# A change to a kernel

A Trainium2 kernel in Tile. Each change is traced through the code before it is run; then its result is given, and at the end why.

## The inputs

From the reference program:

~~~python
kernel_name = 'mk_gnn_resnorm_d1_gnn_r8_658456'
_drawn_inputs = setup_inputs
def setup_inputs(seed: int=0):
    np.random.seed(seed)
    _w = jnp.asarray
    def _rec_inputs():
        import jax
        import jax.numpy as jnp
        _gk = jax.random.key(seed)
        x = -0.0005121 + 1.001 * jax.random.normal(jax.random.fold_in(_gk, 1), (12500, 64), jnp.float32)
        src = jax.random.randint(jax.random.fold_in(_gk, 2), (400000,), 0, 12500, jnp.int32)
        dst = jnp.minimum((12500 * jax.random.uniform(jax.random.fold_in(_gk, 3), (400000,)) ** 2.0).astype(jnp.int32), 99999)
        _o = jnp.argsort(dst, stable=True)
        src = src[_o]
        dst = dst[_o]
        edge_attr_64 = -9.77346e-05 + 0.999888 * jax.random.normal(jax.random.fold_in(_gk, 12), (400000, 64), jnp.float32)
        return (x, src, dst, edge_attr_64)
    x, src, dst, edge_attr_64 = _rec_inputs()
    def _L0_gnn_setup():
        import jax, jax.numpy as jnp
        import numpy as np
        N_NODES = 6250
        N_EDGES = 100000
        NDIM_IN = 64
        EDIM = 64
        NDIM_OUT = 64
        key = jax.random.key(seed)
        ks = jax.random.split(key, 8)
        def xav(k, shape):
            fan_in, fan_out = (shape[0], shape[-1])
            std = np.sqrt(2.0) * np.sqrt(2.0 / (fan_in + fan_out))
            return jax.random.normal(k, shape, dtype=jnp.float32) * std
        return {'nfeats': jax.random.normal(ks[0], (N_NODES, NDIM_IN), dtype=jnp.float32), 'efeats': jax.random.normal(ks[1], (N_EDGES, EDIM), dtype=jnp.float32), 'W_ne': xav(ks[2], (NDIM_IN + EDIM, NDIM_OUT)), 'W_attn': xav(ks[3], (2 * NDIM_IN + EDIM, 1)), 'b_attn': jnp.zeros((1,), dtype=jnp.float32), 'W_out': xav(ks[4], (NDIM_IN + NDIM_OUT, NDIM_OUT)), 'src': jax.random.randint(ks[5], (N_EDGES,), 0, N_NODES, dtype=jnp.int64 if jax.config.jax_enable_x64 else jnp.int32), 'dst': jax.random.randint(ks[6], (N_EDGES,), 0, N_NODES, dtype=jnp.int64 if jax.config.jax_enable_x64 else jnp.int32)}
    _L0_gnn_all = _L0_gnn_setup()
    _L0_gnn_in = {k: v for k, v in _L0_gnn_all.items() if k in ('W_ne', 'W_attn', 'b_attn', 'W_out')}
    del _L0_gnn_all
    return {'x': x, 'src': src, 'dst': dst, 'edge_attr_64': edge_attr_64, 'L0_gnn_W_ne': _L0_gnn_in['W_ne'], 'L0_gnn_W_attn': _L0_gnn_in['W_attn'], 'L0_gnn_b_attn': _L0_gnn_in['b_attn'], 'L0_gnn_W_out': _L0_gnn_in['W_out']}
def setup_inputs(seed=0):
    import zlib
    import numpy as np
    out = dict(_drawn_inputs(seed))
    spreads = {}
    factors = {}
    for name, (base, spread) in spreads.items():
        noise = np.random.default_rng([zlib.crc32(name.encode()), seed]).standard_normal(out[name].shape)
        drawn = base * np.exp(spread * noise) if base else spread * noise
        out[name] = jnp.asarray(drawn.astype(out[name].dtype))
    for name, factor in factors.items():
        out[name] = (out[name] * factor).astype(out[name].dtype)
    return out
~~~

## The kernel

This version passes the check below. Parts that the changes do not touch are left out, as marked.

~~~python
from contextlib import ExitStack, nullcontext
import concourse.bass as bass
import concourse.tile as tile
from concourse import mybir
from concourse.bass import ds
from concourse.masks import make_identity
from concourse._compat import with_exitstack
F32 = mybir.dt.float32
I32 = mybir.dt.int32
AF = mybir.ActivationFunctionType
OP = mybir.AluOpType
AX = mybir.AxisListType
P = 128
T = 4
# ... lines 15 to 23 left out
BIG = 5
LOWS = 6
# ... lines 26 to 30 left out
ZB = 9
ROUNDS = (10, 9, 10, 5, 15, 14, 9, 9, 8, 12, 9, 10, 7, 11, 8)
DB = len(ROUNDS)
LOOKS = ((146, 5),)
EACHS = ((94, 5), (138, 4))
EACH = max(n for _, n in LOOKS + EACHS)
CHUNKS = ((34, 1), (15, 1), (10, 1), (9, 3), (8, 1), (4, 1), (7, 1), (3, 1), (6, 1), (4, 1), (6, 1), (3, 1), (4, 2), (3, 1))
NODS = ((14, 2), (34, 3), (63, 4), (89, 5), (108, 6), (138, 7), (146, 8))
FIT = 5
# ... lines 40 to 46 left out
NBC = 4
# ... lines 48 to 55 left out
def sorted_path(ctx, tc, x, dst, idx, edge, w_ne, w_attn, b_attn, w_out, out, flag):
    nc = tc.nc
    N, D = x.shape
    E = edge.shape[0]
    NB = (N + P - 1) // P
    NFULL = N // P
# ... lines 62 to 67 left out
    const = ctx.enter_context(tc.tile_pool(name="const", bufs=1))
# ... lines 69 to 120 left out
    ends_of, pens_of, line = strip[0:1], strip[32:33], strip[64:65]
# ... lines 122 to 169 left out
    feats = loop.enter_context(tc.tile_pool(name="feats", bufs=ZB))
    tiny = loop.enter_context(tc.tile_pool(name="tiny", bufs=2))
    psum = loop.enter_context(tc.tile_pool(name="psum", bufs=2, space=bass.MemoryType.PSUM))
    def cut(bank, *widths):
        at, out_ = 0, []
# ... lines 175 to 180 left out
    slots, count_, alpha, win, ysum = cut(fixed, S, P, T * BG, SG * S, SG * T)
# ... lines 182 to 193 left out
    pps = psum.tile([P, 512], F32, name="pps", bufs=1)
# ... lines 195 to 208 left out
        at = 0
# ... lines 210 to 215 left out
        assert max(n for _, n in NODS) <= FIT + 3
# ... lines 217 to 318 left out
    def scores(g0, n, zx, drel, b0, plain):
# ... lines 320 to 325 left out
        pr = feats.tile([P, EACH, T, D], F32, name="pr", bufs=1)
# ... lines 327 to 339 left out
        at = pr[:, :, :, 0:Sk]
# ... lines 341 to 348 left out
        of = edge[g0 * GE:(g0 + n) * GE, :]
# ... lines 350 to 371 left out
    def big():
        return work.tile([P, P, T], F32, name="big", bufs=BIG)
# ... lines 374 to 376 left out
        nc.scalar.activation(flat_, row, AF.Square, bias=p_col)
# ... lines 378 to 380 left out
        return psum.tile([P, SG, P], F32, name="pg", bufs=4).rearrange("p a b -> p (a b)")
# ... lines 382 to 386 left out
    def look_rows(g0, n, loads):
        ed, wrow = loads
        many = nodes_of(g0)
        assert many == nodes_of(g0 + n - 1)
        pr = feats.tile([P, EACH, T, D], F32, name="pr", bufs=1)
        total = tiny.tile([P, 2, EACH, T], F32, name="total")[:, :, 0:n]
        nc.vector.tensor_tensor(pr[:, 0:n], ed[:, 0:n], w_edge.unsqueeze(1).to_broadcast([P, n, T, D]), op=OP.mult)
        nc.vector.tensor_reduce(total[:, 0], pr[:, 0:n], axis=AX.X, op=OP.add)
        at = pr[:, 0].rearrange("p t f -> p (t f)")[:, 0:n * T * many].rearrange("p (g t n) -> p g t n", g=n, n=many)
# ... lines 396 to 399 left out
        nc.vector.tensor_reduce(total[:, 1], at, axis=AX.X, op=OP.add)
        y0 = kept_at(g0)
        nc.vector.tensor_tensor(y_dense[:, :, y0:y0 + n].rearrange("p t g -> p g t"), total[:, 0], total[:, 1], op=OP.add)
    def look_scores(g, found):
        pr = feats.tile([P, EACH, T, D], F32, name="pr", bufs=1)
        hits = pr.rearrange("p g t f -> p (g t f)")[:, 0:T * NB].rearrange("p (t h) -> p t h", t=T)
# ... lines 406 to 408 left out
        picked = tiny.tile([P, T], F32, name="picked")
        nc.vector.tensor_reduce(picked, hits, axis=AX.X, op=OP.add)
        y = y_dense[:, :, kept_at(g)]
        nc.vector.tensor_tensor(y, y, picked, op=OP.add)
    def count_steps(g):
        wide = NB * min(FIT, nodes_of(g))
        more = max(0, nodes_of(g) - FIT) * NB
        assert more <= 2 * NB
        to = psum.tile([P, SG, P], F32, name="pg", bufs=4).rearrange("p a b -> p (a b)")[:, 0:wide]
        lows = []
        for t0 in range(0, T, T // 2):
            ts = range(t0, t0 + T // 2)
            highs = []
            for t in ts:
                hi = big().rearrange("l p t -> l (p t)")[:, 0:wide]
                nc.scalar.activation(hi, places[:, 0:wide], AF.Square, bias=place[:, t, g:g + 1])
                nc.scalar.activation(hi, hi, AF.Relu, scale=-1.0, bias=1.0)
                lows.append(work.tile([P, P], F32, name="lows", bufs=LOWS))
                nc.vector.tensor_scalar(lows[t], count_, low[:, t, g:g + 1], kept[:, t, kept_at(g):kept_at(g) + 1],
                                        op0=OP.is_equal, op1=OP.mult)
                highs.append(hi)
            for t, hi in zip(ts, highs):
                mm(to, lows[t], hi, start=(t == 0), stop=(t == T - 1))
            if more:
                hi = big().rearrange("l p t -> l (p t)")[:, 0:len(ts) * more].rearrange("l (t h) -> l t h", h=more)
                for i, t in enumerate(ts):
                    nc.scalar.activation(hi[:, i], places[:, wide:wide + more], AF.Square, bias=place[:, t, g:g + 1])
                nc.scalar.activation(hi, hi, AF.Relu, scale=-1.0, bias=1.0)
                for i, t in enumerate(ts):
                    mm(more_nodes[g % 2][:, 0:more], lows[t], hi[:, i], start=(t == 0), stop=(t == T - 1), skip_group_check=True)
# ... lines 439 to 449 left out
    def dense_sum(g, to):
# ... lines 451 to 454 left out
        at = counts[:, :, ds(vs[0], n)]
        nc.vector.tensor_tensor(at, at, to.rearrange("p (h n) -> p h n", n=n), op=OP.add)
        more = nodes_of(g) - FIT
        if more > 0:
            at = counts[:, :, ds(vs[0] + FIT, more)]
            nc.vector.tensor_tensor(at, at, more_nodes[g % 2][:, 0:more * NB].rearrange("p (j h) -> p h j", h=NB), op=OP.add)
# ... lines 461 to 464 left out
        at = counts[:, :, ds(vs[0], 1)]
        nc.vector.tensor_scalar(at, at, fac, None, op0=OP.mult)
    def dense_weights(g0, n):
        many = nodes_of(g0)
        w = tiny.tile([P, WD], F32, name="wd", bufs=1)[:, 0:T * EACH * many]
# ... lines 470 to 476 left out
    def late_weights():
        many = nodes_of(DC)
        assert many == nodes_of(DG - 1) and LATER <= ROUNDS[-1] == DG - DC
        w = tiny.tile([P, WD], F32, name="wd", bufs=1)[:, 0:LATER * T * many]
# ... lines 481 to 487 left out
    def late_products(g0, n, zx, w):
        many = nodes_of(DC)
        pg = psum.tile([P, SG, P], F32, name="pg", bufs=4)[:, 0:n, 0:many]
        for g in range(n):
            for t in range(T):
                mm(pg[:, g, :], zx[:, g, t, 1:EW + D], w[:, g0 - DC + g, t, :],
                                 start=(t == 0), stop=(t == T - 1))
        return g0, n, pg
    def late_sums(g0, n, pg):
        _, vs = nc.values_load_multi_w_load_instructions(
            dn[0:1, g0:g0 + n], engines=(EngineType.DVE,), min_val=0, max_val=DN - 1,
            skip_runtime_bounds_check_because=within)
        for g in range(n):
            at = accd[:, ds(vs[g], nodes_of(DC))]
            nc.vector.tensor_tensor(at, at, pg[:, g, :], op=OP.add)
# ... lines 503 to 507 left out
    def edge_products(g0, n, ep, w, bank_):
# ... lines 509 to 511 left out
        for h in range(0, n, 2):
            of = flat_[:, h * T * D:min(h + 2, EACH) * T * D]
# ... lines 514 to 532 left out
    def node_pick(g0, pairs):
        pr = feats.tile([P, EACH, T, D], F32, name="pr", bufs=1)
        mine = pr[:, 0]
        nc.vector.tensor_tensor(mine, pairs[:, 0:HC * D].rearrange("p (h f) -> p h f", f=D),
                                own.unsqueeze(2).to_broadcast([P, HC, D]), op=OP.mult)
        sums_ = work.tile([P, D], F32, name="sums_", bufs=1)
        nc.vector.tensor_reduce(sums_, mine.rearrange("p h f -> p f h"), axis=AX.X, op=OP.add)
# ... lines 540 to 547 left out
        at = accd[0:D, ds(node_of(g0), ND)]
        nc.vector.tensor_tensor(at, at, z, op=OP.add)
# ... lines 550 to 562 left out
    def neighbours(k, d=None):
# ... lines 564 to 569 left out
        rows_ = [(0, g0, n)] if d is None else [(0, g0, n), (DO, begins[d], ROUNDS[d])]
# ... lines 571 to 583 left out
    def between(k):
# ... lines 585 to 587 left out
        nfar = tiny.tile([P, 1], F32, name="nfar")
# ... lines 589 to 591 left out
        same = rows.tile([P, P + 1], F32, name="same", bufs=2)
        nc.scalar.activation(same, step, AF.Relu, bias=1.0)
# ... lines 594 to 602 left out
    def lines_of(step, same, pen):
        rw = tiny.tile([1, 4, P], F32, name="rw", bufs=1)
# ... lines 605 to 607 left out
    def softmax(k, about, carry, d=None, carry_d=None):
        G = sizes[k]
        first = carry is None
# ... lines 611 to 613 left out
        end_d = at_d + HQ * (0 if d is None else ROUNDS[d])
        assert d is None or G == BS
        step, same, pen = about[0:3]
# ... lines 617 to 625 left out
        if carry_d is not None:
            nc.scalar.activation(top[:, at_d:at_d + 1], carry_d[0], AF.Copy)
        elif d is not None:
# ... lines 629 to 653 left out
        if d is not None:
            nc.vector.tensor_tensor_scan(top[:, at_d + 1:end_d + 1], rw[:, 0, of_d], ends[:, 0, of_d],
                                         top[:, at_d:at_d + 1] if carry_d is not None else FLOOR, OP.add, OP.max)
# ... lines 657 to 666 left out
        if meets:
            less = tiny.tile([1, 2], F32, name="over")
# ... lines 669 to 671 left out
        for i, came in ((0, carry), (at_d, carry_d)):
            if came is not None:
                over = tiny.tile([1, 2], F32, name="over")
# ... lines 675 to 686 left out
        if d is not None:
            nc.vector.tensor_tensor_scan(rts[:, of_d][:, ::-1], rw[:, 3, of_d][:, ::-1], ends[:, 1, of_d][:, ::-1],
                                         rts[:, end_d:end_d + 1] if meets else 0.0, OP.mult, OP.add)
            nc.vector.tensor_tensor_scan(den[:, at_d + 1:end_d + 1], rw[:, 2, of_d], ends[:, 0, of_d],
                                         den[:, at_d:at_d + 1] if carry_d is not None else 0.0, OP.mult, OP.add)
# ... lines 692 to 702 left out
        for c, (i, came) in enumerate(((0, carry), (at_d, carry_d))):
            if came is None:
                facs.append(None)
# ... lines 706 to 708 left out
            part = tiny.tile([1, 1], F32, name="part")
            nc.vector.reciprocal(part, both_)
            keep = tiny.tile([1, 1], F32, name="keep")
            nc.scalar.activation(keep, part, AF.Copy, scale=den[:, i:i + 1])
            facs.append(ini[:, 2 + 2 * c:3 + 2 * c])
# ... lines 714 to 717 left out
        if meets:
            share_ = tiny.tile([1, 4], F32, name="share_")
# ... lines 720 to 728 left out
    def weights(g0, n, hot, b0):
# ... lines 730 to 732 left out
        w = work.tile([P, SG, T, S], F32, name="w", bufs=4)[:, :, :, 0:Sk]
# ... lines 734 to 739 left out
        return psum.tile([P, SG, P], F32, name="pg", bufs=4)[:, :, 0:widths[k]]
    def products(k, pg, zx, w, groups, r=P, n=None):
# ... lines 742 to 753 left out
    def add_in(g0, n, pg, b0, fac):
# ... lines 755 to 758 left out
        for g in range(n):
            if g == 0 and fac is not None:
# ... lines 761 to 767 left out
    before = ExitStack()
    pre = before.enter_context(tc.tile_pool(name="pre", bufs=2))
# ... lines 770 to 785 left out
    for c0 in range(0, NB, CB):
        c1 = min(c0 + CB, NB)
        f1 = min(c1, NFULL)
        xt = xall[:, c0:c1, :]
        if c1 > NFULL:
            nc.vector.memset(xt[:, NFULL - c0:NB - c0, :], 0.0)
            nc.sync.dma_start(out=xt[0:TAIL, NFULL - c0, 1:EW], in_=x[NFULL * P:N, :])
# ... lines 793 to 796 left out
        xts.append(xt)
# ... lines 798 to 802 left out
    for a, b in halves:
        ids.append(pre.tile([P, P, 2 * T], I32, name=f"ids{a}", bufs=1)[0:b - a])
# ... lines 805 to 815 left out
    with before:
        def window(k):
            nc.gpsimd.indirect_dma_start(
                out=wks[k], out_offset=None, in_=sdflat.rearrange("(r s) -> r s", s=S),
                in_offset=bass.IndirectOffsetOnAxis(ap=d0p[:, k:k + 1], axis=1))
        def dots(c0, c1, by, to):
# ... lines 822 to 825 left out
            nc.vector.tensor_reduce(to, prod[:, :n, :], axis=AX.X, op=OP.add)
# ... lines 827 to 834 left out
        with tc.manual_schedule(engines={EngineType.DVE, EngineType.Pool, EngineType.Activation, EngineType.PE, EngineType.SP}):
# ... lines 836 to 840 left out
            psd = psum.tile([P, SG, P], F32, name="pg", bufs=4)[0:NB, 0, :]
# ... lines 842 to 854 left out
            pwt = psum.tile([P, SG, P], F32, name="pg", bufs=4)
# ... lines 856 to 869 left out
                pb = psum.tile([P, SG, P], F32, name="pg", bufs=4).rearrange("p k n -> p (k n)")
# ... lines 871 to 885 left out
            nc.vector.tensor_reduce(fars[0:1, NK + len(spans):NK + len(spans) + 1], over_, axis=AX.X, op=OP.max)
# ... lines 887 to 912 left out
    work = loop.enter_context(tc.tile_pool(name="work", bufs=2))
# ... lines 914 to 919 left out
    def raised():
        worst = tiny.tile([P, 4], F32, name="worst")
        bad = tiny.tile([P, 4], F32, name="bad")
        for i, (col, op) in enumerate(((fars, OP.max), (ups, OP.max), (lates, OP.max), (earlies, OP.min))):
            nc.vector.tensor_reduce(worst[:, i:i + 1], col, axis=AX.X, op=op)
        nc.vector.tensor_scalar(bad[:, 0:3], worst[:, 0:3], 0.0, None, op0=OP.is_gt)
        nc.vector.tensor_scalar(bad[:, 3:4], worst[:, 3:4], 0.0, None, op0=OP.is_lt)
        pbad = psum.tile([P, SG, P], F32, name="pg", bufs=4)[0:1, 0, 0:4]
        mm(pbad, ones_col, bad, start=True, stop=True)
        some = tiny.tile([1, 1], F32, name="some")
        nc.vector.tensor_reduce(some, pbad, axis=AX.X, op=OP.max)
        nc.vector.tensor_scalar(some, some, 1.0, None, op0=OP.min)
        nc.vector.tensor_copy(flag, some)
    def size_of(c0):
        return min(NBC, NB - c0)
# ... lines 935 to 937 left out
    def finish0(c0):
        pxt = psum.tile([P, NBC, P], F32, name="pg", bufs=4)
        for j in range(size_of(c0)):
            nc.tensor.transpose(pxt[0:D, j, :], xall[:, c0 + j, 1:EW], ident)
        return c0, pxt
    def finish1(c0, pxt, at_end=False):
        n = size_of(c0)
        assert n % 2 == 0
        if at_end:
            xtt = big().rearrange("l p t -> l (p t)")[:, 0:NBC // 2 * P].rearrange("l (j q) -> l j q", q=P)
        else:
            xtt = work.tile([P, NBC // 2, P], F32, name="xtt", bufs=1)
# ... lines 950 to 953 left out
    def x_part(c0, xtt, po, opens):
        for j in range(0, size_of(c0), 2):
            mm(po[:, j:j + 2, :], xtt[:, j // 2, :], twice, start=opens and j == 0, stop=False,
# ... lines 957 to 962 left out
    def front(c0, xtt, po, opens):
        x_part(c0, xtt, po, opens)
        return c0, po
    def behind_front(c0, po):
        unwrap(c0)
        for j in range(size_of(c0)):
            mm(po[:, j, :], sums_of(c0, j), both, start=False, stop=True,
                             skip_group_check=True)
        return c0, po
    def finish2(c0, xtt):
        n = size_of(c0)
        unwrap(c0)
        po = psum.tile([P, NBC, P], F32, name="pg", bufs=4)[:, 0:n, 0:D]
        x_part(c0, xtt, po, True)
        for j in range(n):
            mm(po[:, j, :], sums_of(c0, j), both, start=False, stop=bool(c0), skip_group_check=True)
            if not c0:
                mm(po[:, j, :], acce[:, j * P:(j + 1) * P], edge_both, start=False, stop=True,
                                 skip_group_check=True)
# ... lines 982 to 990 stand in the diff
            nc.vector.memset(acc[:, 0:DN], 0.0)
        if c0 and c0 * P + RING < N:
            nc.vector.memset(acc[:, a0:a0 + n * P], 0.0)
# ... lines 994 to 1031 stand in the diff
    due = [[] for _ in sizes]
    k = 0
    for c0 in range(DBL, NB, NBC):
        share = min(1.0, (c0 + size_of(c0)) * P / N) ** 0.5
        need = E * share + LATE * (E * share * (1.0 - share)) ** 0.5 + GE / 4
        while k + 1 < len(sizes) and starts[k + 1] * GE < need:
            k += 1
        due[k].append(c0)
    with loop:
# ... lines 1041 to 1048 left out
        def add_up(most=SG * BG):
            while sums and most:
                g0, n, pg, b0, fac = sums.pop(0)
# ... lines 1052 to 1057 left out
        def some_products():
            if later:
                k, g0, n, zx, w, b0, fac, g, pg = later[0]
                pg = bank(k) if pg is None else pg
# ... lines 1062 to 1064 left out
                if upto == n:
                    later.pop(0)
                    behind.append((g0, n, pg, b0, fac))
        looks, counting, open_counts = list(range(DG)), [], []
        seen, dense_carry, resolved_at, at_rest = [], None, None, []
        joined = None
        loads = rows_again = None
        def alike(todo, ends_=chunk_ends, each=each_of):
# ... lines 1073 to 1075 left out
            return [todo.pop(0) for _ in range(n)]
        def drawn(steps, between_):
# ... lines 1078 to 1080 left out
            try:
                next(steps)
                assert False
            except StopIteration as end:
                return end.value
        with tc.manual_schedule(engines={EngineType.PE, EngineType.DVE, EngineType.Activation, EngineType.SP, EngineType.Pool}):
            ready, turns = {}, []
            resting, batch_looks, batch_counts = None, [], []
# ... lines 1089 to 1096 left out
            for part in flat[:2]:
                ahead_of(*part)
            turned_x, ready_x, open_ = finish0(DBL), None, None
            edges_of = chunk_of = opened = fac_d = summed = shared = None
            for k, G in enumerate(sizes):
                b0 = starts[k]
                final = k + 1 == len(sizes)
                srcs, drel = lists.pop(k), ready.pop(k)
                more = k + 2 < len(sizes)
                if more:
                    lists[k + 2] = listed(k + 2)
                elif not final:
                    late_list = chunks.tile([P, BS, 2 * T], I32, name="srcs", bufs=3)
                    nc.sync.dma_start(out=late_list[:, 0:LATER], in_=idx[DC:DG].rearrange("g p c -> p g c"))
                if k:
                    joined = resting
                    batch_looks = alike(looks, (), look_of)
                    batch_counts = alike(counting)
                    if batch_looks and batch_looks[-1] + 1 in begins:
                        at_rest.append(round_of(batch_looks[-1]))
                    resting = at_rest.pop(0) if at_rest and joined is None and len(alike(list(counting))) == len(counting) else None
                    assert resting is None or resting + 1 < DB or cleaned[-1] >= 2 * NBC
# ... lines 1119 to 1121 left out
                if 3 <= k < len(sizes) - 3:
                    seen_ = None
                    for name, j in STEPS:
                        if before_.get(name) is not seen_:
                            behind_of[j] = seen_ = before_[name]
                tiles = [ahead.pop(0) if ahead else gather(g0, n, srcs, b0, k == 0, behind_of) for g0, n in lots[k][:3]]
                parts = []
                after, picked_ = None, False
                for i, (g0, n) in enumerate(lots[k]):
                    if i == 3:
                        tiles.append(ahead.pop(0) if ahead else
                                     gather(g0, n, srcs, b0, k == 0, behind_of))
                        if final:
                            late_parts = []
                            for g in range(DC, DG, SG):
                                m = min(SG, DG - g)
                                edges(g, m)
                                late_parts.append((g, m, gather(g, m, late_list, DC, False)))
                            late_w = late_weights()
# ... lines 1141 to 1143 left out
                    if k and i == 0 and batch_looks:
                        loads = look_loads(batch_looks[0], len(batch_looks))
                        rows_ahead = [look_row(batch_looks[0])]
                    if joined is not None and i == 0:
                        nc.scalar.activation(yraw[:, :, DO:DO + ROUNDS[joined]], y_dense[:, :, kept_at(begins[joined]):kept_at(begins[joined]) + ROUNDS[joined]], AF.Copy)
                    if k == 0 and i == len(lots[k]) - 1:
                        for j in range(SOON, NW):
                            m = min(P, NG - j * P)
                            nc.sync.dma_start(out=wins[j][0:m, :], in_=wks[j][0:m])
                    if final and i == 1 and open_:
                        spread_of(*open_)
                    if i == 3 and len(batch_counts) > 4:
                        if opened:
                            opened = node_pick(*opened)
                            picked_ = True
# ... lines 1159 to 1165 stand in the diff
                            open_counts.append(dense_counts(g))
                    hot = scores(g0, n, tiles[i], drel, b0, k == 0)
                    if i + 1 < len(lots[k]):
                        win_ahead(*follows[g0])
                    if i == (0 if final else 1):
                        if more:
                            as_floats(k + 2, lists[k + 2])
                        if k + 1 < len(sizes):
                            after = between(k + 1)
                    if i == 0:
                        pairs = spare() if chunk_of is not None else None
                        if edges_of or batch_looks or chunk_of is not None:
# ... lines 1178 to 1180 left out
                    parts.append((g0, n, tiles[i], hot))
                    if k and i < min(2, len(batch_looks)):
                        turns.append(look_turn(rows_ahead.pop(0)))
                        if i + 1 < len(batch_looks):
                            rows_ahead.append(look_row(batch_looks[i + 1]))
                    if k and i == 1 and batch_looks:
                        seen.append((batch_looks[0], look_products(turns.pop(0), shared)))
                    if k == 1 and i == 1:
                        nc.vector.memset(counts, 0.0)
                    if k and i == 2 and batch_looks:
                        look_rows(batch_looks[0], len(batch_looks), loads)
                    if i == 1 and pairs is not None:
                        opened = node_products(chunk_of, pairs)
                    if i == 3 and batch_counts:
                        rows_again = dense_edges(batch_counts[0], len(batch_counts), "ep", False)
                    if i == 3:
                        stored()
                        if more:
                            columns_of(k + 2)
                    if final and i == 0 and open_:
                        open_ = centred(*open_)
                    elif open_ and i == (0 if chunk_of is not None else 1) and not final:
                        finish3(*open_)
                        open_ = None
                    if i == 0:
                        about = lines_of(*about)
                        if turned_x:
                            ready_x, turned_x = finish1(*turned_x), None
                        if due[k] and not final:
                            nc.vector.tensor_scalar(earlies[:, k:k + 1], d0b[:, starts[k + 1]:starts[k + 1] + 1],
                                                    -float((due[k][-1] + size_of(due[k][-1])) * P), None, op0=OP.add)
                    marks['part', i] = latest[0]
                    if final and i == 1:
                        fronts = [front(*ready_x, pps[:, 0:NBC * D].rearrange("p (j d) -> p j d", d=D), True)]
# ... lines 1215 to 1221 stand in the diff
                def dense_step(n):
                    nonlocal opened, summed, resolved_at, node_z
                    if n == 1 and final:
                        late_of(k)
                        raised()
                    if n == 0 and opened and not picked_:
                        opened = node_pick(*opened)
                    if n == 0 and summed:
                        edge_sum(*summed)
                        summed = None
                    if seen:
                        look_scores(*seen.pop(0))
# ... lines 1234 to 1239 stand in the diff
                    for half in range(2 if n == 0 else 1):
                        if later:
                            some_products()
                    if n == 0 and opened:
                        node_z = node_turn(*opened, shared)
                    if n == 1 and node_z:
                        node_sum(*node_z)
# ... lines 1247 to 1249 left out
                    if n + 1 < len(batch_looks):
                        if n:
                            turns.append(look_turn(rows_ahead.pop(0)))
                            if n + 2 < len(batch_looks):
                                rows_ahead.append(look_row(batch_looks[n + 2]))
                        seen.append((batch_looks[n + 1], look_products(turns.pop(0), spare())))
                    if n in (0, 2):
                        for g in batch_counts[-2:-1] if n == 0 and len(batch_counts) > 2 else batch_counts[1:][-1:] if n else ():
                            halves_.append(count_steps(g))
# ... lines 1259 to 1264 stand in the diff
                    at = node_of(fac_at[0])
                    for a1 in (accd[:, ds(at, 1)], acce[:, ds(at, 1)]):
                        nc.vector.tensor_scalar(a1, a1, fac_d, None, op0=OP.mult)
                    fac_d = None
                if joined is not None:
                    d, dense_carry = joined, carry_d
                    nc.scalar.activation(kept[:, :, kept_at(begins[d]):kept_at(begins[d]) + ROUNDS[d]], alpha[:, :, DO:DO + ROUNDS[d]], AF.Copy)
                    if joint is not None:
                        assert fac_d is None
                        fac_d = tiny.tile([P, 1], F32, name="fac_c", bufs=1)
                        nc.scalar.activation(fac_d, joint, AF.Copy)
# ... lines 1276 to 1278 left out
                    some_products()
                firsts = []
                if not final:
                    for i, (g0, n, zx, hot) in enumerate(parts[:NOW]):
                        w = weights(g0, n, hot, b0)
                        pg = bank(k)
                        for a in range(0, n, HALF):
                            products(k, pg, zx, w, range(a, min(a + HALF, n)), n=None if a else n)
# ... lines 1287 to 1293 stand in the diff
                        scaled(*open_)
                        open_ = None
                while seen:
# ... lines 1297 to 1304 stand in the diff
                    for i, (g0, n, zx, w) in enumerate(lasts):
# ... lines 1306 to 1311 stand in the diff
                if batch_counts:
                    edges_of = (batch_counts[0], len(batch_counts), rows_again,
                                dense_weights(batch_counts[0], len(batch_counts)))
                    if batch_counts[-1] + 1 in chunk_ends:
                        chunk_of = batch_counts[-1] + 1 - chunk_ends[batch_counts[-1] + 1]
                if after:
                    about = after
                    at_ends(*about)
                if done and ready_x:
                    assert done.pop(0) == ready_x[0]
                    open_, ready_x = finish2(*ready_x), None
# ... lines 1323 to 1325 left out
                for g0, n, zx, hot in parts[NOW:]:
                    later.append([k, g0, n, zx, weights(g0, n, hot, b0), b0, None, 0, None])
                while open_counts:
                    dense_sum(*open_counts.pop(0))
                if fac_d is not None and fac_at[1] == k and fac_at[0] not in chunk_ends:
                    dense_keep(fac_at[0], fac_d)
                sums.extend(firsts)
                if more:
                    ready[k + 2] = slots_of(k + 2)
            assert resolved_at is not None and not (looks or counting or edges_of or summed)
            add_up()
# ... lines 1337 to 1345 stand in the diff
    E = edge.shape[0]
    NB = (N + P - 1) // P
    NFULL = N // P
    TAIL = N - NFULL * P
    NG = idx.shape[0]
    NSLOT = U + LOOK
    RW = D + 2
    AW = D + RW
    const = ctx.enter_context(tc.tile_pool(name="const", bufs=1))
# ... lines 1355 to 1367 left out
    part = const.tile([P, 1], F32, name="part")
    nc.gpsimd.iota(part, pattern=[[0, 1]], base=0, channel_multiplier=1,
# ... lines 1370 to 1374 left out
    nc.vector.tensor_scalar(negslot, part, -FAR, None, op0=OP.mult)
    blk_col = const.tile([P, 1], F32, name="blk_col")
    nc.vector.tensor_scalar(blk_col, part, -float(NB), None, op0=OP.add)
# ... lines 1378 to 1384 left out
    nc.vector.memset(xt[:, NFULL:NB, :], 0.0)
    nc.vector.memset(xt[:, :, D + 1:D + 2], 1.0)
    CB = 14
    with tc.tile_pool(name="pre", bufs=2) as pre:
        for c0 in range(0, NB, CB):
            c1 = min(c0 + CB, NB)
            f1 = min(c1, NFULL)
# ... lines 1392 to 1396 left out
            if c1 > NFULL:
                nc.sync.dma_start(out=xt[0:TAIL, NFULL, 0:D], in_=x[NFULL * P:N, :])
            for k, to in ((0, xt[:, c0:c1, D]), (1, st[:, c0:c1, 0])):
# ... lines 1400 to 1403 left out
                nc.vector.tensor_reduce(to, prod[:, :n, :], axis=AX.X, op=OP.add)
# ... lines 1405 to 1415 left out
    with tc.tile_pool(name="rng", bufs=1) as rng, \
            tc.tile_pool(name="rngp", bufs=1, space=bass.MemoryType.PSUM) as rngp:
# ... lines 1418 to 1432 left out
        for op, to in ((OP.min, gmin), (OP.max, gmax)):
            nc.vector.tensor_reduce(to[:, 0:j1], dg[:, 0:j1, :], axis=AX.X, op=op)
            nc.vector.tensor_reduce(to[0:n_last, j1:j1 + 1], dg[0:n_last, j1:j1 + 1, :], axis=AX.X, op=op)
# ... lines 1436 to 1442 left out
        nc.vector.tensor_scalar(lo, part, float(P), None, op0=OP.mult)
        nc.vector.tensor_scalar(hi, part, float(P), float(P - 1), op0=OP.mult, op1=OP.add)
# ... lines 1445 to 1456 left out
        nc.vector.tensor_reduce(last, mark, axis=AX.XY, op=OP.max)
        nc.vector.tensor_scalar(gno, gno, -1.0, float(NG + 1), op0=OP.mult, op1=OP.add)
        nc.vector.tensor_tensor(mark, met, gno, op=OP.mult)
        nc.vector.tensor_reduce(nfirst, mark, axis=AX.XY, op=OP.max)
# ... lines 1461 to 1484 left out
    work = ctx.enter_context(tc.tile_pool(name="work", bufs=2))
    tiny = ctx.enter_context(tc.tile_pool(name="tiny", bufs=4))
    def entries(psum, to):
        hit = tiny.tile([P, NSLOT], F32, name="hit")
# ... lines 1489 to 1493 left out
        grp = tiny.tile([1, NSLOT], F32, name="grp")
# ... lines 1495 to 1500 left out
    def load(i, u):
# ... lines 1502 to 1508 left out
        for t in range(T):
            nc.gpsimd.indirect_dma_start(
                out=ring[u][:, t, D:AW], out_offset=None, in_=table[:, :],
                in_offset=bass.IndirectOffsetOnAxis(ap=ring_idx[u][:, t:t + 1], axis=0))
    def scores(psum, i):
# ... lines 1514 to 1516 left out
        dcol = tiny.tile([P, T], F32, name="dcol")
# ... lines 1518 to 1521 left out
        pen = work.tile([P, T, P], F32, name="pen")
        nc.scalar.activation(pen, pd, AF.Abs, bias=negslot, scale=FAR)
        prod = work.tile([P, T, D], F32, name="prod")
        nc.vector.tensor_tensor(prod, z[:, :, 0:D], w_edge.to_broadcast([P, T, D]), op=OP.mult)
        s = tiny.tile([P, T], F32, name="s")
        nc.vector.tensor_reduce(s, prod, axis=AX.X, op=OP.add)
# ... lines 1528 to 1532 left out
    def maxima(b, pd, pen, psc):
        m = work.tile([P, T, P], F32, name="m")
        gm = tiny.tile([P, 1], F32, name="gm")
# ... lines 1536 to 1539 left out
        y = tiny.tile([P, 1], F32, name="y")
        nc.vector.tensor_tensor(y, gm, sb[:, 0:1], op=OP.add)
        top = tiny.tile([P, 1], F32, name="top")
        nc.vector.scalar_tensor_tensor(top, y, SLOPE, y, op0=OP.mult, op1=OP.max)
        nc.vector.tensor_tensor(top, top, sb[:, 2:3], op=OP.max)
        bias = tiny.tile([P, 3], F32, name="bias")
# ... lines 1546 to 1548 left out
        low = work.tile([P, T, P], F32, name="low")
        nc.scalar.activation(low, m, AF.Exp, bias=bias[:, 1:2], scale=SLOPE)
        corr = tiny.tile([P, 1], F32, name="corr")
        nc.scalar.activation(corr, bias[:, 2:3], AF.Exp)
        return low, corr
    def weights(psum, pd, low):
        w = work.tile([P, T, P], F32, name="w")
# ... lines 1556 to 1559 left out
        wt = work.tile([P, T, P], F32, name="wt")
# ... lines 1561 to 1563 left out
        pg = psum.tile([P, AW], F32, name="pg", bufs=1)
# ... lines 1565 to 1569 left out
        nc.vector.scalar_tensor_tensor(ab, ab, corr, pg, op0=OP.mult, op1=OP.add)
    with tc.tile_pool(name="psum", bufs=2, space=bass.MemoryType.PSUM) as psum:
# ... lines 1572 to 1577 left out
        with tc.For_i(0, n_items, U):
            nc.vector.tensor_scalar(kk, kk, float(U), None, op0=OP.add)
            entries(psum, ent_next)
            with tc.manual_schedule():
                ahead = scores(psum, 0)
                weighed = summed = None
                for i in range(U):
# ... lines 1585 to 1589 left out
                    if summed is not None:
# ... lines 1591 to 1593 left out
                    if weighed is not None:
# ... lines 1595 to 1599 left out
    with tc.tile_pool(name="fin", bufs=2) as fin, \
            tc.tile_pool(name="finp", bufs=2, space=bass.MemoryType.PSUM) as finp:
        NBC = 4
        for c0 in range(0, NB, NBC):
            n = min(NBC, NB - c0)
            bs = slice(c0, c0 + n)
            rden = fin.tile([P, NBC], F32, name="rden")
            nc.vector.tensor_scalar(rden[:, :n], acc[:, bs, AW - 1], 1e-30, None, op0=OP.max)
            nc.vector.reciprocal(rden[:, :n], rden[:, :n])
            gn = fin.tile([P, NBC, 2 * D], F32, name="gn")
            nc.vector.tensor_tensor(gn[:, :n, :], acc[:, bs, 0:2 * D],
                                    rden[:, :n].unsqueeze(2).to_broadcast([P, n, 2 * D]), op=OP.mult)
            pgt = finp.tile([P, NBC, P], F32, name="pgt")
            pxt = finp.tile([D, NBC, P], F32, name="pxt")
# ... lines 1614 to 1616 left out
            gt = fin.tile([P, NBC, P], F32, name="gt")
            nc.scalar.activation(gt[:, :n, :], pgt[:, :n, :], AF.Copy)
            xtt = fin.tile([D, NBC, P], F32, name="xtt")
            nc.scalar.activation(xtt[:, :n, :], pxt[:, :n, :], AF.Copy)
            pz = finp.tile([D, NBC, P], F32, name="pz")
            nc.tensor.matmul(pz[:, :n, :], wne, gt[:, :n, :], start=True, stop=True)
            zt = fin.tile([D, NBC, P], F32, name="zt")
            nc.vector.tensor_copy(zt[:, :n, :], pz[:, :n, :])
            po = finp.tile([P, NBC, D], F32, name="po")
            for j in range(n):
                nc.tensor.matmul(po[:, j, :], xtt[:, j, :], wout[:, 0, :], start=True, stop=False)
                nc.tensor.matmul(po[:, j, :], zt[:, j, :], wout[:, 1, :], start=False, stop=True)
            yv = fin.tile([P, NBC, D], F32, name="yv")
            nc.vector.scalar_tensor_tensor(yv[:, :n, :], po[:, :n, :], 0.0, xt[:, bs, 0:D],
                                           op0=OP.max, op1=OP.add)
            stat = fin.tile([P, 2, NBC], F32, name="stat")
            nc.vector.tensor_reduce(stat[:, 0, :n], yv[:, :n, :], axis=AX.X, op=OP.add)
# ... lines 1634 to 1637 left out
            sq = fin.tile([P, NBC, D], F32, name="sq")
            nc.scalar.activation(sq[:, :n, :], yv[:, :n, :], AF.Square)
            nc.vector.tensor_reduce(stat[:, 1, :n], sq[:, :n, :], axis=AX.X, op=OP.add)
# ... lines 1641 to 1647 left out
            f1 = min(c0 + n, NFULL)
# ... lines 1649 to 1652 left out
            if c0 + n > NFULL:
                nc.sync.dma_start(out=out[NFULL * P:N, :], in_=yv[0:TAIL, NFULL - c0, :])
# ... lines 1655 to 1667 left out
):
# ... lines 1669 to 1673 left out
    odd = nc.values_load(flag[0:1, 0:1], min_val=0, max_val=1,
                         skip_runtime_bounds_check_because="it is zero or one")
# ... lines 1676 to 1678 left out
def _groups(src, dst):
    import numpy as np
    n = src.shape[0]
# ... lines 1682 to 1684 left out
    parts = [np.concatenate([rows(src), rows(dst)], axis=2)]
    if n > full * GE:
        held = np.full(full * GE - (n - GE), -1, dst.dtype)
        last = np.concatenate([held, dst[full * GE:]])
        parts.append(np.concatenate([src[n - GE:].reshape(1, P, T), last.reshape(1, P, T)], axis=2))
    return np.ascontiguousarray(np.concatenate(parts, axis=0))
def kernel(x, src, dst, edge_attr_64, L0_gnn_W_ne, L0_gnn_W_attn, L0_gnn_b_attn, L0_gnn_W_out):
# ... lines 1692 to 1707 left out
    for name, a in arrays.items():
        a = np.ascontiguousarray(a)
        maps[f"in_{name}_dram"] = a
        args.append(nc.dram_tensor(f"in_{name}_dram", a.shape, mybir.dt.from_np(a.dtype),
                                   kind="ExternalInput").ap())
    args.append(nc.dram_tensor("out_0_dram", arrays["x"].shape, F32, kind="ExternalOutput").ap())
# ... lines 1714 to 1717 left out
~~~

## The check

Each version is built for the chip and then run in the instruction-level simulator with its race detector on. The run must end, and the outputs must be finite and agree with the reference within bounds. A version can fail by a data race, a semaphore race, a deadlock, NaN or inf, wrong values, a read of memory that it has not written, or a refusal by the build. The simulator fills memory that was never written with NaN and refuses most reads of bytes that still belong to an earlier tile. Tile gives a tile its slot at its first write; tiles of one tag take their slots in the order in which the code first writes them, while other ready work may be reordered; a deadlock over slots is found when the kernel is built.

## Change 1, to the kernel above

~~~diff
--- before.py
+++ after.py
@@ -982,9 +982,9 @@
         if c0:
             cleaned.append(c0 + n)
         return c0, po
-    def centred(c0, po):
-        n = size_of(c0)
-        nf = min(n, NFULL - c0)
+    def centred(c0, po, n=None):
+        joint = n
+        n = n or size_of(c0)
         a0 = c0 * P % RING
         if c0 == DBL:
             nc.vector.tensor_tensor(accd[:, 0:DN], accd[:, 0:DN], acc[:, 0:DN], op=OP.add)
@@ -994,38 +994,38 @@
         if c0:
             zeroed.append(c0 + n)
         nc.vector.scalar_tensor_tensor(po, po, 0.0, xall[:, c0:c0 + n, 1:EW], op0=OP.max, op1=OP.add)
-        mean = tiny.tile([P, NBC], F32, name="mean")[:, 0:n]
+        mean = tiny.tile([P, NBC + NBC // 2], F32, name="mean")[:, 0:n]
         nc.vector.tensor_reduce(mean, po, axis=AX.X, op=OP.add)
-        yo = work.tile([P, NBC, D], F32, name="yo", bufs=2)
+        yo = (big().rearrange("l p t -> l (p t)")[:, 0:n * D].rearrange("l (j d) -> l j d", d=D) if joint
+              else work.tile([P, NBC, D], F32, name="yo", bufs=2))
         nc.vector.scalar_tensor_tensor(yo[:, 0:n, :], mean.unsqueeze(2).to_broadcast([P, n, D]), -1.0 / D, po, op0=OP.mult, op1=OP.add)
-        sq = feats.tile([P, EACH, T, D], F32, name="pr", bufs=1)[:, 0]
-        nc.scalar.activation(sq[:, 0:n, :], yo[:, 0:n, :], AF.Square)
-        return c0, yo, sq, tiny.tile([P, NBC], F32, name="var")[:, 0:n]
+        sq = feats.tile([P, EACH, T, D], F32, name="pr", bufs=1).rearrange("p g t f -> p (g t) f")[:, 0:n]
+        nc.scalar.activation(sq, yo[:, 0:n, :], AF.Square)
+        return c0, yo, sq, tiny.tile([P, NBC + NBC // 2], F32, name="var")[:, 0:n]
     def spread_of(c0, yo, sq, var):
-        nc.vector.tensor_reduce(var, sq[:, 0:size_of(c0), :], axis=AX.X, op=OP.add)
+        nc.vector.tensor_reduce(var, sq, axis=AX.X, op=OP.add)
     def scaled(c0, yo, sq, var, more=False):
-        n = size_of(c0)
+        n = var.shape[-1]
         nc.scalar.activation(var, var, AF.Sqrt, scale=1.0 / D, bias=eps_col)
         if more:
             nc.scalar.activation(scrap_row[:, 0:1], ones_col[0:1, :], AF.Exp)
         nc.vector.reciprocal(var, var)
         nc.vector.tensor_tensor(yo[:, 0:n, :], yo[:, 0:n, :], var.unsqueeze(2).to_broadcast([P, n, D]), op=OP.mult)
-        unstored.append((c0, yo))
+        unstored.append((c0, n, yo))
         if not more:
             stored()
     unstored = []
     def stored():
         while unstored:
-            c0, yo = unstored.pop(0)
-            n = size_of(c0)
+            c0, n, yo = unstored.pop(0)
             nf = min(n, NFULL - c0)
             if nf:
                 nc.sync.dma_start(out=out[c0 * P:(c0 + nf) * P, :].rearrange("(b p) f -> p b f", p=P),
                                   in_=yo[:, 0:nf, :])
             if n > nf:
                 nc.scalar.dma_start(out=out[NFULL * P:N, :], in_=yo[0:TAIL, n - 1, :])
-    def finish3(c0, po, more=True):
-        parts_ = centred(c0, po)
+    def finish3(c0, po, more=True, n=None):
+        parts_ = centred(c0, po, n)
         spread_of(*parts_)
         scaled(*parts_, more=more)
     cleaned, zeroed = [0], [0]
@@ -1159,7 +1159,7 @@
                         while open_counts:
                             dense_sum(*open_counts.pop(0))
                         open_counts.append(dense_counts(batch_counts[2]))
-                    if k and i == 1 and (batch_looks or batch_counts or joined is not None):
+                    if k and i == 1 and (batch_looks or batch_counts or joined is not None or final):
                         add_up()
                     if k and i in (1, 2):
                         for g in batch_counts[i - 1:i] if i == 1 or len(batch_counts) > 3 else ():
@@ -1215,7 +1215,7 @@
                         c0 = ready_x[0] + NBC
                         assert NB - NBC // 2 <= c0 < NB
                         x1 = finish1(*finish0(c0), at_end=True)
-                        fronts.append(front(*x1, pps[:, 3 * P:512].rearrange("p (j d) -> p j d", d=D), False))
+                        fronts.append(front(*x1, pps[:, NBC * D:NBC * D + size_of(x1[0]) * D].rearrange("p (j d) -> p j d", d=D), False))
                         x0 = finish1(*finish0(0), at_end=True)
                 node_z = None
                 halves_ = []
@@ -1234,6 +1234,8 @@
                     if n in (0, 2):
                         while open_counts:
                             dense_sum(*open_counts.pop(0))
+                    if final and n == 2:
+                        late_sums(*late_parts[0])
                     if n > 0 and behind:
                         sums.append(behind.pop(0))
                     add_up(1)
@@ -1259,6 +1261,8 @@
                             next(halves_[0])
                     elif halves_:
                         open_counts.append(rest_of(halves_.pop()))
+                    if final and n in (0, 3):
+                        late_parts[n // 3] = late_products(*late_parts[n // 3], late_w)
                     marks['turn', n] = latest[0]
                 fac, joint, carry, carry_d = drawn(softmax(k, about, carry, joined, dense_carry if joined is not None else None), dense_step)
                 if fac_d is not None and k > fac_at[1]:
@@ -1287,7 +1291,7 @@
                         firsts.append((g0, n, pg, b0, fac if i == 0 else None))
                         marks['sums', i] = latest[0]
                 if final:
-                    late_parts = [late_products(*part, late_w) for part in late_parts]
+                    assert len(late_parts) == 2
                     nc.scalar.activation(scrap_row[:, 0:1], ones_col[0:1, :], AF.Sqrt)
                     lasts = [(g0, n, zx, weights(g0, n, hot, b0)) for g0, n, zx, hot in parts]
                     if open_:
@@ -1297,8 +1301,7 @@
                     look_scores(*seen.pop(0))
                 assert not final or not open_counts
                 if final:
-                    for part in late_parts:
-                        late_sums(*part)
+                    late_sums(*late_parts[1])
                 sums.extend(behind)
                 behind.clear()
                 if final:
@@ -1306,6 +1309,7 @@
                         pg = bank(k)
                         products(k, pg, zx, w, range(n), rows_of(g0, n), n)
                         sums.append((g0, n, pg, b0, fac if i == 0 else None))
+                    x0 = finish2(*x0)
                     break
                 add_up()
                 edges_of = chunk_of = None
@@ -1337,9 +1341,8 @@
             assert done == [c0 for c0, _ in fronts] and open_ is None
             for part in fronts:
                 behind_front(*part)
-            fronts.append(finish2(*x0))
-        for part in fronts:
-            finish3(*part, more=False)
+        finish3(*x0, more=False)
+        finish3(fronts[0][0], pps[:, 0:(NB - fronts[0][0]) * D].rearrange("p (j d) -> p j d", d=D), more=False, n=NB - fronts[0][0])
 def general_path(ctx, tc, x, dst, idx, edge, w_ne, w_attn, b_attn, w_out, out):
     nc = tc.nc
     N, D = x.shape
~~~

### Trace

1. The diff in order.
 - `centred` takes `n=None` and drops `nf`. "mean" and "var" (tiny) widen from 4 to 6 columns, `yo` may be a `big()` tile, and `sq` becomes an n-block view of "pr".
 - `spread_of`, `scaled` and `stored` take the block count from `sq`, `var` or the queue entry, and `finish3` passes a new argument `n` on to `centred`.
 - `add_up()` at i == 1 also runs in the final batch.
 - The second front moves from `pps` columns 384:512 to 256:384.
 - `late_sums(*late_parts[0])` moves into `dense_step` n == 2, and the two `late_products` calls into n == 0 and n == 3 (tag "pg").
 - The list build of `late_parts` becomes an assert, and the late loop becomes `late_sums(*late_parts[1])`.
 - `x0 = finish2(*x0)` moves ahead of `break`.
 - The tail becomes one `finish3` for block 0 and one six-block `finish3` over `pps[:, 0:384]`.

2. Shapes of the joint tail. N = 12500 gives NB = 98, NFULL = 97, TAIL = 84. The assert `NB - NBC // 2 <= c0 < NB` with steps of 4 puts the second front at 96 with size 2, so the first is 92 with size 4. `NB - fronts[0][0]` is 6. The first front uses 0:256 and the second 256:384, so the slice 0:384 is exactly six blocks of 64 in block order. Under the old 384:512 it would have had a gap; the move closes that.

3. Do the accumulate bits survive the move? `x_part` for 92 has `start=opens and j == 0`, which clears the whole bank; for 96 `opens` is False. The PSUM page of the Trainium skill says that a matmul without `first_mm` overwrites where the bit is clear, and that the clear covers the whole 2 KiB bank on the written quadrants. Columns 256:384 are therefore clear when the second front arrives, just as 384:512 were. Any later `start` in this bank would also have damaged the first front before the change. Other uses of `pps` columns are in left-out lines; nothing printed keeps data in 256:384 across this point.

4. `centred(92, po, 6)`: `mean[:, 0:6]` fits a width of 6. `yo` is `big()` with 512 columns, of which 384 are used. `sq` flattens EACH * T = 20 rows of 64 and takes six, so the Square and the reduce agree at [P, 6, 64]. `xall[:, 92:98, 1:EW]` ends exactly at NB. The in-place VectorE operation has one PSUM tensor input and an fp32 PSUM output, both allowed. `nf` is not read in the printed remainder of `centred`, including its memset lines.

5. `stored` for (92, 6, yo): nf = min(6, 5) = 5, so the main DMA writes rows 11776 to 12416 from `yo[:, 0:5]`, and the tail writes 12416:12500 from `yo[0:84, 5]`. Ordinary blocks give n = 4 through `var.shape[-1]`, since `var` is already sliced to n. Block 0 gives nf = 4 and no tail. All rows are written once.

6. Does `dense_step` reach n = 3, and are the names set? `late_parts` and `late_w` are built at i == 3 of the final part loop, before softmax. The look code in the same function takes `batch_looks[n + 1]` for batches of up to 5, which needs n = 0 to 3. The index `n // 3` gives 0 for n = 0 and 1 for n = 3. If n = 3 were skipped, a batch of five would leave a look undone. LATER is ROUNDS[-1] = 8, and the new assert requires exactly two parts.

7. Late sums against scaling: `late_sums(*late_parts[0])` now runs inside softmax, while `accd[:, ds(at, 1)]` is multiplied by `fac_d` after softmax. The first late group starts at group 138, whose node could be the scaled column. Is `fac_d` still pending in the final batch? The last round's `joined` needs `resting`, which is taken when the remaining counting fits one batch. CHUNKS sum to 138, and round 13 covers groups 127 to 138, counted as 4, 4, 3. That places the last round's join in the batch counting the final 3, or later if looks lag.

8. Continuing step 7: the closing assert demands `not (... edges_of ...)`, and the printed clear of `edges_of` sits after the final `break`. On the printed lines, counted edges must then have been consumed before the final batch. If the join came with that last count, it is at least two batches before the end, and the scaling `k > fac_at[1]` falls in the next batch, before the final. The assignment of `fac_at` is left out, so this rests on its being the joining batch. The new `or final` term points the same way, since `joined` alone would have opened that branch already. No printed line puts a pending `fac_d` in the final batch.

9. Other work on `accd`: `node_sum` at n == 1 and late additions at n == 2 commute as additions. DVE is in order and Tile adds the waits on PE's results.

10. `finish2(*x0)` before the last `add_up()`: does block 0 miss sums? `centred(DBL)` folded `acc[:, 0:DN]` into `accd` and zeroed those columns; late `sums`, which belong to the last nodes of the sorted list, go to the ring. The second late part is added by `late_sums(*late_parts[1])` just before. `edge_both` reads `acce`, whose `edge_sum` is at n == 0. Block 0 is therefore complete on the printed lines. `sums_of` and `unwrap` are left out.

11. Slots of "pg", bufs=4. In the final batch `add_up()` at i == 1 empties the earlier `sums`. Late part 0 is written after n == 0's products and read by DVE at n == 2. `raised` takes a tile at n == 1 and reads it at once. PE waiting for a slot waits on DVE reads that do not depend on PE's later writes. After `lasts`, block 0's `po` waits for one of the `add_up()` reads after `break`, which need only products PE has already issued. `po` then stays live until `finish3(*x0)`, while `behind_front` uses only `pps`. No cycle is found.

12. "pr" (bufs=1): block 0's `sq` is reduced by `spread_of` before the joint `sq` is written. The joint `yo` takes a `big` slot after the `at_end` transposes were consumed by PE. "yo" keeps its 2 slots.

13. `add_up()` in the final batch at i == 1 only brings forward ring additions in the same queue order, with each factor applied on its own entry.

14. Forecast: shapes, rows, bits and slots close. The riskiest access is the early `late_sums` into `accd` ahead of a possible `fac_d` multiply; the final assert on `edges_of` and the one-batch delay indicate that the multiply is already past. Left-out `fac_at`, `pps` and `unwrap` lines leave some doubt. The version is expected to pass.

Verdict before the run: it passes the check (chance of passing: 79 in 100).

### Result

The version passed the check. It also gave the right result on a Trainium2 chip.

## Why change 1 passed

A near version deadlocked:

~~~text
DeadlockException: Deadlock detected!
Tile pg_30437 (needed by I-30438, InstMatmult from kernel.py::199) is waiting for a slot of tag 'pg' (without tag= or offset=, a tile's tag is its name) of pool 'psum' (bufs=4); all of that tag's slots are held by pg_30006, pg_30370, pg_30388, pg_30406.
If the tiles on a line above must be live at the same time, raise bufs= for their tag or give some of them another tag.
  line 1717, in kernel: with tile.TileContext(nc) as tc:
~~~

From that version to this one:

~~~diff
--- before.py
+++ after.py
@@ -1160,5 +1160,5 @@
                             dense_sum(*open_counts.pop(0))
                         open_counts.append(dense_counts(batch_counts[2]))
-                    if k and i == 1 and (batch_looks or batch_counts or joined is not None):
+                    if k and i == 1 and (batch_looks or batch_counts or joined is not None or final):
                         add_up()
                     if k and i in (1, 2):
~~~

The tightest place is the four-slot tag "pg" in the final batch. The change adds `late_products` at n == 0, whose tile stays live until `late_sums(*late_parts[0])` at n == 2. At n == 0 `some_products` can also run twice, and at n == 1 `raised` asks for `pbad`, also a "pg" tile, before that step's `add_up(1)`.

A tile left in `sums` from the previous batch would make the fifth. The line with `or final` lets `add_up()` read those tiles at i == 1, so their slots are free before softmax.

The near version lacks only that term. Its message says a tile needed by an InstMatmult waits while pg_30006, pg_30370, pg_30388 and pg_30406 hold all slots. Likely pg_30006 is the undrained sum, the next three, 18 ids apart, are two product tiles and late part 0, and pg_30437 is `pbad`. The message does not name them.

VectorE would then meet `nc.vector.tensor_reduce(some, pbad, ...)` before the addition that frees pg_30006, and that reduce needs the blocked matmul. The deciding rule, that a held slot must be released by work not placed behind the waiter, follows from the code's manual order; the message itself reports only the full slots.

The chip run also gave the right result.

The trace in hindsight. Step 11 decided it: it says that `add_up()` at i == 1 "empties the earlier `sums`". It did not count the live tiles at `raised`.

Step 13 is incomplete in "only brings forward ring additions": bringing them forward also frees "pg" slots, and without the call the near version deadlocks.



Steps 3, 7, 8 and 10 rested on left-out lines for `pps`, `fac_at`, `sums_of` and `unwrap`. For this input the pass settles those doubts as far as the outputs show.

To carry over. When a change makes a PSUM tile live across steps of a manually ordered schedule, count every live tile of its tag at each later request, and check that the read that frees a slot is not queued behind a reader of the requested tile.
